# A change to a kernel

A Trainium2 kernel in raw Bass. Each change is traced through the code before it is run; then its result is given, and at the end why.

## The inputs

From the reference program:

~~~python
kernel_name = 'mk_gnn_preln_d4_gnn_r8_5c3e33'
~~~

The reference program's inputs, by name, type and shape:

~~~text
x: float32 [12500, 64]
src: int32 [212500]
dst: int32 [212500]
edge_type_65: int32 [212500]
edge_weight: float32 [212500]
edge_weight_n2: float32 [212500]
L0_gnn_W: float32 [2, 65, 64, 64]
L0_gnn_root: float32 [2, 64, 64]
L0_gnn_bias: float32 [2, 64]
L0_gnn_res_W: float32 [2, 64, 64]
L0_gnn_res_b: float32 [2, 64]
L1_gnn_W: float32 [64, 64]
L1_gnn_b: float32 [64]
L1_gnn_deg_coeff: float32 [2]
L1_gnn_coeff_param: float32 [3]
L1_gnn_scale_param: float32 [1]
L2_gnn_W: float32 [64]
L2_gnn_a: float32 [128]
L3_gnn_W: float32 [64, 64]
L3_gnn_b: float32 [64]
~~~

## The kernel

This version passes the check below. Parts that the changes do not touch are left out, as marked.

~~~python
from contextlib import ExitStack
import concourse.bass as bass
from concourse import mybir
ALU = mybir.AluOpType
ACT = mybir.ActivationFunctionType
AX = mybir.AxisListType
F32 = mybir.dt.float32
BF16 = mybir.dt.bfloat16
I32 = mybir.dt.int32
U16 = mybir.dt.uint16
ENG = mybir.EngineType
P = 128
D = 64
N = 12500
NB = -(-N // P)
NLAST = N - (NB - 1) * P
E = 212500
# ... lines 18 to 31 stand in the diff
        self.now = 0
    def up(self, by=1):
        self.now += by
        return by
def cast_rows(ap, n):
    return ap.broadcast_to([n, ap.shape[1]])
class Signals:
# ... lines 39 to 42 left out
    def new(self, name):
        self.held.append(self.nc.alloc_semaphore(name))
        return self.held[-1]
# ... lines 46 to 49 left out
signals = Signals()
class Step:
    def __init__(self, g, slot, half):
        self.g, self.slot, self.half = g, slot, half
# ... lines 54 to 59 left out
    def first(self):
        return isinstance(self.g, int) and self.g == 0
# ... lines 62 to 81 left out
def wait_positive(eng, sem, value):
    if isinstance(value, int) and value <= 0:
        return
    eng.wait_ge(sem, value)
def load_blocks(nc, engine, row, g, width=WIDE):
    _, values = nc.values_load_multi_w_load_instructions(
        row[:, bass.ds(g * G, G)], engines=[engine], min_val=0, max_val=(NB - 1) * width,
        skip_runtime_bounds_check_because="the row is clipped to the last block when it is made")
    return values
def edge_pass(nc, name, kind, c, rec, f_index, f_local, acc, aw, table=None, tw=0,
              own=None, ow=0, own_row=None, acc_row=None, beside=None):
# ... lines 93 to 101 left out
        def sb(n, shape, dt=F32):
            return ctx.enter_context(nc.sbuf_tensor(f"{name}_{n}", shape, dt))
# ... lines 104 to 108 left out
        sums = [ps(f"sums{s}", [P, banks, 512]) for s in range(2)]
# ... lines 110 to 161 left out
                def _(pool):
                    beside["pool"](pool)
# ... lines 164 to 290 left out
                        dve.tensor_scalar(small[:, 4, :], small[:, 3, :], 0.0, c["coeff"][:, 0:1], ALU.max, ALU.mult).then_inc(weighed, 1)
                        dve.tensor_scalar(small[:, 5, :], small[:, 3, :], 0.0, c["coeff"][:, 1:2], ALU.min, ALU.mult).then_inc(weighed, 1)
# ... lines 293 to 333 left out
    halves = (slice(0, NB // 2), slice(NB // 2, NB))
    with ExitStack() as ctx:
        stat = ctx.enter_context(nc.sbuf_tensor(f"{name}_stat", [P, 3, NB], F32))
        done = signals.new(f"{name}_done")
# ... lines 338 to 343 left out
            def _(act):
                for k, half in enumerate(halves):
                    act.wait_ge(done, 3 + k)
                    nc.scalar.activation(tmp[:, half, 0:D], h[:, half, :], ACT.Square).then_inc(squared, 1)
                act.wait_ge(done, 7)
                nc.scalar.activation(stat[:, 1, :], stat[:, 1, :], ACT.Sqrt).then_inc(rooted, 1)
# ... lines 350 to 368 left out
def times_weights(nc, name, c, h, w2, f, consume, k):
    pairs = NB // 2
    with ExitStack() as ctx:
# ... lines 372 to 376 left out
        copied, turned, turned_out, product, used, copy_turn = (
            signals.new(f"{name}_{n}") for n in names)
        with nc.Block() as block:
            @block.scalar
            def _(act):
# ... lines 382 to 386 left out
                def step(s):
# ... lines 388 to 390 left out
                    nc.scalar.copy(ht[s.slot][:, :], tp[s.slot][:, 0:P]).then_inc(turned_out, 1)
                over_pairs(act, step)
            @block.tensor
            def _(pe):
                def step(s):
                    pe.wait_ge(copied, s.g + 1)
# ... lines 397 to 399 left out
                    wait_positive(pe, used, (s.g - 1) * k)
# ... lines 401 to 406 left out
            def _(dve):
                def step(s):
# ... lines 409 to 446 stand in the diff
        "turned": signals.new(f"{name}_turned"),
        "fed": signals.new(f"{name}_fed"),
# ... lines 449 to 451 left out
    buf = [ctx.enter_context(nc.sbuf_tensor(f"{name}_buf{s}", [P, 2, YW], F32))[:, :, :] for s in range(YB - 2)]
    buf += [spare[:, k * 2 * YW:(k + 1) * 2 * YW].rearrange("p (b w) -> p b w", b=2) for k in range(2)]
    tp = ctx.enter_context(nc.psum_tensor(f"{name}_tp", [P, 2, 2, P], BF16))
    out = [ctx.enter_context(nc.psum_tensor(f"{name}_out{s}", [P, 2, 512], F32)) for s in range(2)]
    turned_out = signals.new(f"{name}_turned_out")
# ... lines 457 to 465 stand in the diff
        def transposes(s):
# ... lines 467 to 472 left out
        def step(s):
            if not s.last(1, pairs):
                transposes(s.next())
# ... lines 476 to 484 stand in the diff
                    mm = pe.matmul(o, other, w13[:, at], start=False, stop=True)
# ... lines 486 to 488 left out
    def act_program(act, feed=None):
        def turn_out(s):
            act.wait_ge(turned, s.g + 1)
            wait_positive(act, product, (s.g - 1) * YC)
            nc.scalar.copy(ht[s.slot][:, :, :, :], tp[:, :, :, :]).then_inc(turned_out, 1)
        def step(s):
# ... lines 495 to 498 left out
            for q in range(YC):
# ... lines 500 to 506 stand in the diff
        turn_out(Step(0, 0, 0))
        over_pairs(act, step)
    def sp_program(sp):
        def step(s):
# ... lines 511 to 525 stand in the diff
                    a, b = half * (NB // 2), (half + 1) * (NB // 2)
                    sp.dma_start(table.rearrange("(b p) d -> p b d", p=P)[:, a:b, :], tile[:, a:b, :]).then_inc(stored, 16)
                sp.wait_ge(stored, 32)
def make_records(nc, c, src, dst, etype, ew, ew2, deg_coeff, rec_a, rec_b, key_a, key_b, falls, scratch):
    with ExitStack() as ctx:
        def sb(n, shape, dt=F32):
            return ctx.enter_context(nc.sbuf_tensor(f"rec_{n}", shape, dt))
        def sem(n):
            return signals.new(f"rec_{n}")
        s_i, d_i, t_i = (scratch[0:EP, k * EC:(k + 1) * EC].bitcast(I32) for k in range(3))
        n_i = sb("whole", [EP, EC], I32)
        w1, w2 = sb("w1", [EP, EC]), sb("w2", [EP, EC])
        dc = sb("dc", [P, 2])
        neg = sb("neg", [EP, EC])
        after = sb("after", [EP, 1], I32)
        loaded, done, exps = sem("loaded"), sem("done"), sem("exps")
        ra, rb = rec_a[0:EP, 0:EC, :], rec_b[0:EP, 0:EC, :]
        n = Count()
        with nc.Block() as block:
            @block.sync
            def _(sp):
                for to, of in ((s_i, src), (d_i, dst), (t_i, etype), (w1, ew), (w2, ew2)):
                    sp.dma_start(to[:, :], of.rearrange("(p c) -> p c", c=EC)).then_inc(loaded, 16)
                sp.dma_start(dc[:, :], cast_rows(deg_coeff.rearrange("(a d) -> a d", a=1), P)).then_inc(loaded, 16)
                with nc.allow_non_contiguous_dma(reason="one value of each partition, once"):
                    sp.dma_start(after[0:EP - 1, :], dst.rearrange("(p c) -> p c", c=EC)[1:EP, 0:1]).then_inc(loaded, 16)
            @block.vector
            def _(dve):
# ... lines 554 to 556 left out
                dve.wait_ge(loaded, 112)
# ... lines 558 to 560 left out
                done_all()
                dve.tensor_tensor(neg[:, :], neg[:, :], w2[:, :], ALU.min).then_inc(done, n.up())
# ... lines 563 to 569 stand in the diff
                done_all()
                dve.tensor_reduce(falls[:, 0:1], rb[:, 0:EC - 1, 3], AX.X, ALU.add).then_inc(done, n.up())
# ... lines 572 to 576 left out
                dve.tensor_single_scalar(n_i[:, :], s_i[:, :], P - 1, ALU.bitwise_and).then_inc(done, n.up())
# ... lines 578 to 581 left out
                dve.tensor_single_scalar(n_i[:, :], s_i[:, :], 7, ALU.logical_shift_right).then_inc(done, n.up())
                done_all()
                dve.tensor_copy(key_b[:, :], n_i[:, :]).then_inc(done, n.up())
                dve.tensor_tensor(rb[:, :, 3], s_i[:, :], d_i[:, :], ALU.not_equal).then_inc(done, n.up())
# ... lines 586 to 594 left out
            def _(act):
                act.wait_ge(done, 4)
                nc.scalar.activation(neg[:, :], neg[:, :], ACT.Exp).then_inc(exps, 1)
                act.wait_ge(exps, 1)
                nc.scalar.activation(neg[:, :], neg[:, :], ACT.Ln, bias=1.0).then_inc(exps, 1)
class Chain:
    def __init__(self, name):
        self.sem, self.now = signals.new(name), 0
    def wait(self, eng):
        wait_positive(eng, self.sem, self.now)
    def up(self, by=1):
        self.now += by
        return by
def count_blocks(dve, c, t, key, k):
    before = k.now
# ... lines 610 to 619 left out
    before = k.now
# ... lines 621 to 639 left out
        dve.tensor_scalar(t["after"][0:NB, :], t["iota_t"][0:NB, q * QT:(q + 1) * QT], t["end_col"][0:NB, :], None,
                          ALU.is_ge).then_inc(compared, 1)
# ... lines 642 to 653 left out
        def sb(n, shape, dt=F32):
            return ctx.enter_context(nc.sbuf_tensor(f"begin_{n}", shape, dt))
        whole, last_i = sb("whole", [P, NB], I32), sb("last_i", [P, NB], I32)
        first, last, ends, some = (sb(n, [P, NB]) for n in ("first", "last", "ends", "some"))
# ... lines 658 to 662 left out
        stored, counted, prefixed, compared, tiled, chose, found, iotas = (
            signals.new(f"begin_{n}") for n in
            ("stored", "counted", "prefixed", "compared", "tiled", "chose", "found", "iotas"))
        with nc.Block() as block:
            @block.sync
            def _(sp):
                tail = (NT + 1) * P - E
                sp.dma_start(lin[0:E, :].rearrange("(p c) f -> p (c f)", c=EC),
                             rec_a[0:EP, 0:EC, :].rearrange("p c f -> p (c f)")).then_inc(stored, 16)
                sp.dma_start(lin[E:(NT + 1) * P, :].rearrange("(p r) f -> p (r f)", r=2), pad[0:tail // 2, 0:8]).then_inc(stored, 16)
                sp.wait_ge(stored, 32)
            @block.gpsimd
            def _(pool):
                pool.iota(t["iota_t"], [[1, TC * P]], base=0, channel_multiplier=0,
                          allow_small_or_imprecise_dtypes=True).then_inc(iotas, 1)
                pool.iota(number[:, :], [[P, TC]], base=0, channel_multiplier=1,
                          allow_small_or_imprecise_dtypes=True).then_inc(iotas, 1)
# ... lines 680 to 692 left out
                dve.memset(t["ones_e"], 1.0).then_inc(k.sem, k.up())
# ... lines 694 to 738 left out
def order_a_by_scatter(nc, c, t, key_a, place, rec_a, lin, unsorted, before_row, start_row):
# ... lines 740 to 746 left out
    def places(dve):
        dve.tensor_tensor(t["base"][0:EP, :], start_row[0:EP, :], before_row[0:EP, :], ALU.add).then_inc(k.sem, k.up())
        k.wait(dve)
        dve.tensor_scalar(t["base"][0:EP, :], t["base"][0:EP, :], -1.0, None, ALU.add).then_inc(k.sem, k.up())
        k.wait(dve)
        find_places(dve, c, t, key_a, place, k, turn)
        k.wait(dve)
        dve.tensor_copy(t["whole"], place).then_inc(k.sem, k.up())
    with nc.Block() as block:
        @block.vector
        def _(dve):
            if_unsorted(dve, places)
    with ExitStack() as moving:
        act_s, pool_s = scatter_records(nc, moving, "move_a", rec_a, t["whole"], lin, 0, EC // SC)
        with nc.Block() as block:
            @block.scalar
            def _(act):
                if_unsorted(act, act_s)
# ... lines 765 to 771 stand in the diff
        tp = [ctx.enter_context(nc.psum_tensor(f"items_tp{s}", [P, 4, P], F32)) for s in range(2)]
        read = [signals.new(f"items_read{s}") for s in range(TC)]
        turned, taken, named = (signals.new(f"items_{n}") for n in ("turned", "taken", "named"))
        rows = lin.rearrange("(t e) f -> t (e f)", e=P)
        with nc.Block() as block:
            @block.gpsimd
            def _(pool):
                for q in range(TC):
                    pool.indirect_dma_start(got[:, q, :], None, rows,
                                            bass.IndirectOffsetOnAxis(ap=item[:, q:q + 1], axis=0)).then_inc(read[q], 16)
            @block.tensor
            def _(pe):
                for q in range(TC):
                    pe.wait_ge(read[q], 16)
                    wait_positive(pe, taken, q - 1)
                    fields = got[:, q, :].rearrange("p (e f) -> p e f", f=4)
                    for f in range(4):
                        mm = pe.transpose(tp[q % 2][:, f, :], fields[:, :, f], c["ident"][:, :])
                    mm.then_inc(turned, 1)
            @block.scalar
            def _(act):
                for q in range(TC):
                    act.wait_ge(turned, q + 1)
                    n = min(P, TT - q * P)
                    nc.scalar.copy(rec_a[:, q * P:q * P + n, :], tp[q % 2][:, :, 0:n].rearrange("p f t -> p t f")).then_inc(taken, 1)
            @block.vector
            def _(dve):
                dve.wait_ge(taken, TC)
                dve.scalar_tensor_tensor(out=rec_a[:, :, 2], in0=tiles_a[:, :], scalar=-float(P), in1=rec_a[:, :, 2],
# ... lines 801 to 807 stand in the diff
        count_blocks(dve, c, t, key, k)
        k.wait(dve)
        dve.sem_inc(m["counted"], 1)
        dve.wait_ge(m["prefixed"], 1)
        dve.tensor_scalar(t["tiles_i"][:, :], counts_ps[:, 1, 0:NB], float(P - 1), None, ALU.add).then_inc(k.sem, k.up())
        k.wait(dve)
        dve.tensor_single_scalar(t["tiles_i"][:, :], t["tiles_i"][:, :], 7, ALU.logical_shift_right).then_inc(k.sem, k.up())
        k.wait(dve)
        dve.tensor_copy(t["tiles"][:, :], t["tiles_i"][:, :]).then_inc(k.sem, k.up())
        k.wait(dve)
        dve.tensor_tensor_scan(t["ends"][:, :], c["ones"][:, 0:NB], t["tiles"][:, :], 0.0, ALU.mult, ALU.add).then_inc(k.sem, k.up())
        k.wait(dve)
        dve.tensor_tensor(t["base"][:, :], t["ends"][:, :], t["tiles"][:, :], ALU.subtract).then_inc(k.sem, k.up())
        k.wait(dve)
        dve.tensor_scalar(t["base"][:, :], t["base"][:, :], float(P), -1.0, ALU.mult, ALU.add).then_inc(k.sem, k.up())
        k.wait(dve)
        dve.tensor_tensor(t["base"][0:EP, :], t["base"][0:EP, :], counts_ps[0:EP, 0, 0:NB], ALU.add).then_inc(k.sem, k.up())
# ... lines 825 to 828 left out
        dve.tensor_copy(t["whole"], place).then_inc(k.sem, k.up())
        k.wait(dve)
        dve.tensor_single_scalar(place_i, t["whole"], P - 1, ALU.bitwise_and).then_inc(k.sem, k.up())
# ... lines 832 to 844 left out
    at = [ctx.enter_context(nc.sbuf_tensor(f"{name}_at{s}", [EP, SC], I32)) for s in range(2)]
# ... lines 846 to 849 left out
        copy = eng.copy if eng.engine == ENG.Activation else eng.tensor_copy
# ... lines 851 to 870 left out
    whole = ctx.enter_context(nc.sbuf_tensor(f"{name}_whole", [P, 2, D], F32))
    split, turn = signals.new(f"{name}_split"), signals.new(f"{name}_feed_turn")
    K = 6
# ... lines 874 to 900 left out
        width = pad.shape[1]
        rows = table.rearrange("(p t) f -> p (t f)", p=P)
        with nc.Block() as block:
            @block.sync
            def _(sp):
                for k in range(TT * 4 // width):
                    sp.dma_start(rows[:, k * width:(k + 1) * width], pad[:, :]).then_inc(filled, 16)
                sp.wait_ge(filled, TT * 4 // width * 16)
def load_order(nc, name, table, rec):
    with ExitStack() as ctx:
        loaded = signals.new(f"{name}_loaded")
        with nc.Block() as block:
            @block.sync
            def _(sp):
                sp.dma_start(rec[:, :, :].rearrange("p t f -> p (t f)"),
                             table.rearrange("(p t) f -> p (t f)", p=P)).then_inc(loaded, 16)
                sp.wait_ge(loaded, 16)
def in_a_row(nc, name, ops):
    with ExitStack() as ctx:
        done = signals.new(f"{name}_done")
        with nc.Block() as block:
            @block.vector
            def _(dve):
                for k, (who, op) in enumerate(ops):
                    if who == "v":
                        wait_positive(dve, done, k)
                        op().then_inc(done, 1)
            @block.scalar
            def _(act):
                for k, (who, op) in enumerate(ops):
                    if who == "a":
                        wait_positive(act, done, k)
                        op().then_inc(done, 1)
def gnn_kernel(nc, x, src, dst, edge_type_65, edge_weight, edge_weight_n2, L0_gnn_W, L0_gnn_root, L0_gnn_bias,
               L0_gnn_res_W, L0_gnn_res_b, L1_gnn_W, L1_gnn_b, L1_gnn_deg_coeff, L1_gnn_coeff_param,
# ... lines 936 to 942 stand in the diff
    with ExitStack() as ctx:
        def sb(n, shape, dt=F32):
            return ctx.enter_context(nc.sbuf_tensor(n, shape, dt))
        h = sb("h", [P, NB * D])
        rec_a = sb("rec_a", [P, TT, 4])
        rec_b = sb("rec_b", [P, TT, 4])
        acc = sb("acc", [P, NB * WIDE])
        tab = sb("tab", [P, NB * WIDE])
        tiles_a = sb("tiles_a", [P, TT], I32)
        tiles_b = sb("tiles_b", [P, TT], I32)
        c = {n: sb(n, [P, P]) for n in ("ident", "iota", "lower", "ones")}
        c["ident_b"] = sb("ident_b", [P, P], BF16)
# ... lines 955 to 961 stand in the diff
                   (("b_cos", D), ("w_att", D), ("a_att", 2 * D), ("b_out", D), ("cp", 3), ("sp", 1))}
        pad_a, pad_b = sb("pad_a", [P, 176]), sb("pad_b", [P, 176])
        acc3 = acc[:, :].rearrange("p (b w) -> p b w", w=WIDE)
        tab3 = tab[:, :].rearrange("p (b w) -> p b w", w=WIDE)
        h3 = h[:, :].rearrange("p (b d) -> p b d", d=D)
        with ExitStack() as inner:
            col = inner.enter_context(nc.sbuf_tensor("col", [P, 1], F32))
            loaded, made, cleared, iotas = (signals.new(n) for n in
                                            ("c_loaded", "c_made", "c_cleared", "c_iotas"))
            with nc.Block() as block:
                @block.gpsimd
                def _(pool):
                    pool.iota(c["iota"][:, :], [[1, P]], base=0, channel_multiplier=0,
                              allow_small_or_imprecise_dtypes=True).then_inc(iotas, 1)
                    pool.iota(col[:, :], [[1, 1]], base=0, channel_multiplier=1,
                              allow_small_or_imprecise_dtypes=True).then_inc(iotas, 1)
# ... lines 978 to 991 left out
                def _(sp):
                    n = Count()
                    def load(to, of):
                        sp.dma_start(to, of).then_inc(loaded, n.up(16))
                    sp.wait_ge(cleared, 1)
                    load(h3[:, 0:NB - 1, :], x[0:(NB - 1) * P, :].rearrange("(b p) d -> p b d", p=P))
# ... lines 998 to 1006 stand in the diff
                    for l in range(2):
                        load(biases[l][:, 0:D], cast_rows(L0_gnn_bias[l:l + 1, :], P))
# ... lines 1009 to 1012 left out
                    sp.wait_ge(loaded, n.now)
        cp, sc = rows_of["cp"], rows_of["sp"]
        in_a_row(nc, "coefficients", [
# ... lines 1016 to 1025 left out
            ("v", lambda: v.tensor_scalar(coeff[:, 6:7], sc[:, :], 0.0, None, ALU.max)),
            ("v", lambda: v.tensor_tensor(coeff[:, 3:4], coeff[:, 6:7], coeff[:, 7:8], ALU.add)),
# ... lines 1028 to 1054 stand in the diff
            "is_b": is_b, "ones_e": ones_e, "rank": acc[0:EP, 2 * EC:3 * EC],
            "whole": tab[0:EP, 0:EC].bitcast(I32), "whole2": tab[0:EP, EC:2 * EC].bitcast(I32),
# ... lines 1057 to 1063 stand in the diff
                                      ("base", [P, NB], F32), ("count", [EP, NB], F32), ("diag", [P, NB], F32),
                                      ("end_col", [P, 1], F32), ("after", [P, QT], F32)):
                    t[n_] = inner.enter_context(nc.sbuf_tensor(f"sort_{n_}", shape, dt))
                counts_ps = inner.enter_context(nc.psum_tensor("counts_ps", [P, 2, 512], F32))
                with ExitStack() as first:
                    falls = first.enter_context(nc.sbuf_tensor("falls", [EP, 2], F32))
                    unsorted = first.enter_context(nc.sbuf_tensor("unsorted", [P, 1], I32))
                    item = first.enter_context(nc.sbuf_tensor("item", [P, TC], I32))
                    before_row, start_row = (first.enter_context(nc.sbuf_tensor(n_, [P, NB], F32)) for n_ in ("before_row", "start_row"))
                    make_records(nc, c, src, dst, edge_type_65, edge_weight, edge_weight_n2, L1_gnn_deg_coeff,
                                 rec_a, rec_b, key_a, key_b, falls, tab)
# ... lines 1075 to 1092 stand in the diff
                        def _(pool):
                            pool_y(pool)
                        @block.sync
                        def _(sp):
                            sp_y(sp)
                        @block.scalar
                        def _(act):
                            act_y(act)
                        @block.tensor
                        def _(pe):
                            pe_b(pe, pe_y)
                        @block.vector
                        def _(dve):
                            dve_b(dve)
                signals.clear()
            with ExitStack() as moving:
                stage_s, pool_s = scatter_records(nc, moving, "move_b0", rec_b, place_b.bitcast(I32), order_b, 0, BESIDE_COUNT)
                edge_pass(nc, "count", "count", c, rec_a, 0, 2, acc, R, acc_row=tiles_a[32:33, :],
                          beside={"act": stage_s, "pool": pool_s})
            in_a_row(nc, "counts", [
                ("v", lambda: v.tensor_reduce(inv_deg[:, :], acc3[:, :, 0:R], AX.X, ALU.add)),
                ("v", lambda: v.tensor_scalar(s_src[:, :], inv_deg[:, :], 1.0, None, ALU.max)),
                ("a", lambda: a.activation(s_src[:, :], s_src[:, :], ACT.Sqrt)),
# ... lines 1116 to 1122 stand in the diff
            row_a, row_b = tiles_a[32:33, :], tiles_b[32:33, :]
            edge_pass(nc, "typed0", "typed", c, rec_a, 0, 2, acc, D, table=typed_table, tw=D, own=tab, ow=R,
                      own_row=row_a, acc_row=row_a)
# ... lines 1126 to 1144 stand in the diff
                feed_turn = signals.new("y1_feed_turn")
                def feed(act, s):
# ... lines 1147 to 1150 left out
                    for n_, of in enumerate((acc, tab)):
                        of = of[:, bass.ds(s.g * P, P)].bitcast(BF16).rearrange("p (b w) -> p b w", w=P)
                        ins = act.copy(pair[:, :, n_, :], of)
                    ins.then_inc(y["fed"], 1)
                with nc.Block() as block:
                    @block.sync
                    def _(sp):
                        sp_y(sp)
                    @block.scalar
                    def _(act):
                        act_y(act, feed)
                    @block.tensor
                    def _(pe):
                        pe_y(pe)
# ... lines 1165 to 1170 stand in the diff
        load_order(nc, "load_b", order_b, rec_b)
# ... lines 1172 to 1174 left out
        xt = sb("xt", [P, NB * D])
        x3 = xt[:, :].rearrange("p (b d) -> p b d", d=D)
        with ExitStack() as inner:
            cleared, loaded = (signals.new(n) for n in ("x_cleared", "x_loaded"))
            with nc.Block() as block:
                @block.vector
                def _(dve):
                    dve.memset(xt[:, (NB - 1) * D:NB * D], 0.0).then_inc(cleared, 1)
                @block.sync
                def _(sp):
                    sp.wait_ge(cleared, 1)
# ... lines 1186 to 1192 stand in the diff
            return ap.unsqueeze(2).broadcast_to([P, NB, n])
        signals.clear()
        normalize(nc, "norm1", x3, h3, acc3)
        with ExitStack() as inner:
            def consume(dve, s, res, used):
                to = tab[:, bass.ds(s.g * (2 * WIDE), 2 * WIDE)].rearrange("p (b w) -> p b w", w=WIDE)[:, :, 0:D]
                dve.tensor_tensor(to, res, rows_of["b_cos"][:, :].unsqueeze(1).broadcast_to([P, 2, D]), ALU.add).then_inc(used, 1)
# ... lines 1200 to 1206 left out
        store_table(nc, "cos_table", tab3, node_table, WIDE)
# ... lines 1208 to 1217 stand in the diff
        in_a_row(nc, "att_begin", [
# ... lines 1219 to 1228 left out
        in_a_row(nc, "att_end", [
            ("v", lambda: v.tensor_scalar(acc3[:, :, D], acc3[:, :, D], 1e-37, None, ALU.max)),
            ("v", lambda: v.reciprocal(s_src[:, :], acc3[:, :, D])),
# ... lines 1232 to 1239 stand in the diff
        normalize(nc, "norm3", x3, h3, acc3)
# ... lines 1241 to 1265 stand in the diff
            with nc.Block() as block:
                @block.sync
                def _(sp):
                    sp.dma_start(out[0:(NB - 1) * P, :].rearrange("(b p) d -> p b d", p=P), x3[:, 0:NB - 1, :]).then_inc(stored, 16)
                    sp.dma_start(out[(NB - 1) * P:N, :], x3[0:NLAST, NB - 1, :]).then_inc(stored, 16)
                    sp.wait_ge(stored, 32)
# ... lines 1272 to 1289 left out
~~~

## The check

Each version is built for the chip and then run in the instruction-level simulator with its race detector on. The run must end, and the outputs must be finite and agree with the reference within bounds. A version can fail by a data race, a semaphore race, a deadlock, NaN or inf, wrong values, a read of memory that it has not written, or a refusal by the build. The simulator fills memory that was never written with NaN and refuses most reads of bytes that still belong to an earlier tile.

## Change 1, to the kernel above

~~~diff
--- before.py
+++ after.py
@@ -18,14 +18,15 @@
 EP = 125
 EC = E // EP
 R = 65
+RT = R + 2
 G = 8
 NG = -(-((E + NB * (P - 1)) // P) // (2 * G)) * 2
 TT = NG * G
 NT = -(-E // P)
 TC = -(-TT // P)
 WIDE = D + 4
+SC = 25
 BESIDE_COUNT = 42
-SC = 25
 LN_EPS = 1e-5
 class Count:
     def __init__(self):
@@ -409,38 +410,52 @@
                     dve.wait_ge(product, s.g + 1)
                     consume(dve, s, out[s.slot][:, :, 0:f], used)
                 over_pairs(dve, step)
-YW = 416
-YC = R * D // YW
+YW = 7 * D
+YC = -(-RT * D // YW)
 YB = 4
-assert YW * YC == R * D and YC % 2 == 0 and 2 * YC % YB == 0
-def split_weights(nc, name, w, parts):
-    HT = -(-R // 2)
+assert YC % 2 == 0 and 2 * YC % YB == 0
+def split_weights(nc, name, w, root, res, parts, first=None):
+    HT = -(-RT // 4)
     with ExitStack() as ctx:
-        tile = ctx.enter_context(nc.sbuf_tensor(f"{name}_whole", [P, HT * D], F32))
-        loaded, done = signals.new(f"{name}_loaded"), signals.new(f"{name}_done")
+        tile = [ctx.enter_context(nc.sbuf_tensor(f"{name}_whole{s}", [P, HT * D], F32)) for s in range(2)]
+        loaded = [signals.new(f"{name}_loaded{s}") for s in range(2)]
+        done, copied = signals.new(f"{name}_done"), signals.new(f"{name}_copied")
         w11, w22, w13 = parts
-        halves = ((0, HT), (HT, R))
+        pieces = [(k, k % 2, k * HT, min((k + 1) * HT, RT)) for k in range(4)]
+        assert pieces[3][2] < R
+        K = 4
         with nc.Block() as block:
             @block.sync
             def _(sp):
-                for k, (a, b) in enumerate(halves):
-                    wait_positive(sp, done, 5 * k)
+                for k, s, a, b in pieces:
+                    if k >= 2:
+                        sp.wait_ge(done, K * (k - 1))
+                    types = min(b, R) - a
                     for to in (0, D):
-                        sp.dma_start(tile[to:to + D, 0:(b - a) * D].rearrange("k (r o) -> k r o", r=b - a),
-                                     w[a:b].rearrange("r k o -> k r o")).then_inc(loaded, 16)
+                        sp.dma_start(tile[s][to:to + D, 0:types * D].rearrange("k (r o) -> k r o", r=types),
+                                     w[a:a + types].rearrange("r k o -> k r o")).then_inc(loaded[s], 16)
+                        if b == RT:
+                            sp.dma_start(tile[s][to:to + D, types * D:(types + 1) * D], root).then_inc(loaded[s], 16)
+                            sp.dma_start(tile[s][to:to + D, (types + 1) * D:(types + 2) * D], res).then_inc(loaded[s], 16)
+            @block.scalar
+            def _(act):
+                for k, s, a, b in pieces:
+                    act.wait_ge(done, K * k + 1)
+                    nc.scalar.copy(w13[0:D, a * D:b * D], w11[0:D, a * D:b * D]).then_inc(copied, 1)
             @block.vector
             def _(dve):
-                for k, (a, b) in enumerate(halves):
-                    at, of = slice(a * D, b * D), slice(0, (b - a) * D)
-                    dve.wait_ge(loaded, 32 * (k + 1))
-                    dve.tensor_copy(w11[:, at], tile[:, of]).then_inc(done, 1)
-                    dve.wait_ge(done, 5 * k + 1)
-                    dve.tensor_copy(w13[0:D, at], w11[0:D, at]).then_inc(done, 1)
-                    dve.tensor_tensor(tile[:, of], tile[:, of], w11[:, at], ALU.subtract).then_inc(done, 1)
-                    dve.wait_ge(done, 5 * k + 3)
-                    dve.tensor_copy(w22[:, at], tile[:, of]).then_inc(done, 1)
-                    dve.wait_ge(done, 5 * k + 4)
-                    dve.tensor_tensor(w13[D:P, at], tile[D:P, of], w22[D:P, at], ALU.subtract).then_inc(done, 1)
+                if first is not None:
+                    first(dve)
+                for k, s, a, b in pieces:
+                    at, whole = slice(a * D, b * D), tile[s][:, 0:(b - a) * D]
+                    dve.wait_ge(loaded[s], 32 * (k // 2 + 1) + (64 if b == RT else 0))
+                    dve.tensor_copy(w11[:, at], whole).then_inc(done, 1)
+                    dve.wait_ge(done, K * k + 1)
+                    dve.tensor_tensor(whole, whole, w11[:, at], ALU.subtract).then_inc(done, 1)
+                    dve.wait_ge(done, K * k + 2)
+                    dve.tensor_copy(w22[:, at], whole).then_inc(done, 1)
+                    dve.wait_ge(done, K * k + 3)
+                    dve.tensor_tensor(w13[D:P, at], whole[D:P, :], w22[D:P, at], ALU.subtract).then_inc(done, 1)
 def typed_rows(nc, ctx, name, c, parts, table, spare):
     y = {
         "pair": [ctx.enter_context(nc.sbuf_tensor(f"{name}_pair{s}", [P, 2, 2, P], BF16)) for s in range(2)],
@@ -457,9 +472,11 @@
     product = signals.new(f"{name}_product")
     taken = signals.new(f"{name}_taken")
     stored = [signals.new(f"{name}_stored{s}") for s in range(YB)]
-    dram = table.rearrange("(b p r) d -> p b (r d)", p=P, r=R)
+    dram = table.rearrange("(b p r) d -> p b (r d)", p=P, r=RT)
     pairs = NB // 2
     w11, w22, w13 = parts
+    def columns(q):
+        return slice(q * YW, min((q + 1) * YW, RT * D))
     def buffer_of(s, q):
         return (s.slot * YC + q) % YB, (s.slot * YC + q) // YB
     def pe_program(pe):
@@ -476,9 +493,9 @@
             pe.wait_ge(turned_out, s.g + 1)
             for q in range(YC):
                 wait_positive(pe, taken, s.g * YC + (q - 1))
-                at = slice(q * YW, (q + 1) * YW)
+                at = columns(q)
                 for j in range(2):
-                    o = out[q % 2][:, j, 0:YW]
+                    o = out[q % 2][:, j, 0:at.stop - at.start]
                     first, other = ht[s.slot][:, j, 0, :], ht[s.slot][:, j, 1, :]
                     pe.matmul(o, first, w11[:, at], start=True, stop=False)
                     pe.matmul(o, first, w22[:, at], start=False, stop=False)
@@ -500,7 +517,8 @@
                 b, uses = buffer_of(s, q)
                 wait_positive(act, stored[b], s.half * (16 * (2 * YC // YB)) + 16 * uses)
                 act.wait_ge(product, s.g * YC + (q + 1))
-                nc.scalar.copy(buf[b], out[q % 2][:, :, 0:YW]).then_inc(taken, 1)
+                w = columns(q).stop - columns(q).start
+                nc.scalar.copy(buf[b][:, :, 0:w], out[q % 2][:, :, 0:w]).then_inc(taken, 1)
         if feed is not None:
             feed(act, Step(0, 0, 0))
             feed(act, Step(1, 1, 0))
@@ -511,15 +529,20 @@
             for q in range(YC):
                 b, _ = buffer_of(s, q)
                 sp.wait_ge(taken, s.g * YC + (q + 1))
-                sp.dma_start(dram[:, bass.ds(s.g * 2, 2), q * YW:(q + 1) * YW], buf[b]).then_inc(stored[b], 16)
+                at = columns(q)
+                sp.dma_start(dram[:, bass.ds(s.g * 2, 2), at], buf[b][:, :, 0:at.stop - at.start]).then_inc(stored[b], 16)
         over_pairs(sp, step)
         for b in range(YB):
             sp.wait_ge(stored[b], 16 * -(-(pairs * YC - b) // YB))
     return y, pe_program, act_program, sp_program
-def store_table(nc, name, tile, table, width):
+def store_table(nc, name, tile, table, width, beside=None):
     with ExitStack() as ctx:
         stored = signals.new(f"{name}_stored")
         with nc.Block() as block:
+            if beside is not None:
+                @block.vector
+                def _(dve):
+                    beside()
             @block.sync
             def _(sp):
                 for half in range(2):
@@ -563,7 +586,7 @@
                 dve.tensor_copy(ra[:, :, 1], s_i[:, :]).then_inc(done, n.up())
                 dve.tensor_copy(ra[:, :, 2], d_i[:, :]).then_inc(done, n.up())
                 dve.tensor_copy(ra[:, :, 3], t_i[:, :]).then_inc(done, n.up())
-                dve.scalar_tensor_tensor(out=ra[:, :, 0], in0=s_i[:, :], scalar=float(R), in1=t_i[:, :],
+                dve.scalar_tensor_tensor(out=ra[:, :, 0], in0=s_i[:, :], scalar=float(RT), in1=t_i[:, :],
                                          op0=ALU.mult, op1=ALU.add).then_inc(done, n.up())
                 dve.tensor_tensor(rb[:, 0:EC - 1, 3], d_i[:, 0:EC - 1], d_i[:, 1:EC], ALU.is_gt).then_inc(done, n.up())
                 dve.tensor_tensor(falls[0:EP - 1, 1:2], d_i[0:EP - 1, EC - 1:EC], after[0:EP - 1, :], ALU.is_gt).then_inc(done, n.up())
@@ -765,7 +788,7 @@
             @block.gpsimd
             def _(pool):
                 if_unsorted(pool, pool_s)
-def read_items(nc, c, lin, item, rec_a, tiles_a, beta):
+def read_items(nc, c, lin, item, rec_a, tiles_a):
     K = TC * 4
     with ExitStack() as ctx:
         got = ctx.enter_context(nc.sbuf_tensor("items", [P, TC, P * 4], F32))
@@ -801,7 +824,7 @@
                                          op0=ALU.mult, op1=ALU.add).then_inc(named, 1)
                 dve.wait_ge(named, 1)
                 dve.tensor_scalar(tiles_a[32:64, :], tiles_a[32:64, :], float(WIDE), None, ALU.mult).then_inc(named, 1)
-def order_b_places(nc, block, dve_first, c, t, key, place, tiles_b, counts_ps, m):
+def order_b_places(nc, dve_first, c, t, key, place, tiles_b, counts_ps, m):
     k = m["chain"]
     def dve_program(dve):
         dve_first(dve)
@@ -936,7 +959,7 @@
                L1_gnn_scale_param, L2_gnn_W, L2_gnn_a, L3_gnn_W, L3_gnn_b, out):
     signals.start(nc)
     v, a = nc.vector, nc.scalar
-    typed_table = nc.dram_tensor("typed_table", [NB * P * R, D], F32).ap()
+    typed_table = nc.dram_tensor("typed_table", [NB * P * RT, D], F32).ap()
     node_table = nc.dram_tensor("node_table", [NB * P, WIDE], F32).ap()
     lin_a = nc.dram_tensor("lin_a", [(NT + 1) * P, 4], F32).ap()
     order_b = nc.dram_tensor("order_b", [P * TT, 4], F32).ap()
@@ -955,7 +978,6 @@
         c["coeff"] = coeff = sb("coeff", [P, 8])
         s_src = sb("s_src", [P, NB])
         inv_deg = sb("inv_deg", [P, NB])
-        root_res = [sb(f"root_res{l}", [P, 2 * D]) for l in range(2)]
         biases = [sb(f"biases{l}", [P, 2 * D]) for l in range(2)]
         w_cos, w_out = sb("w_cos", [P, D]), sb("w_out", [P, D])
         rows_of = {n: sb(n, [P, k]) for n, k in
@@ -998,9 +1020,6 @@
                     load(h3[0:NLAST, NB - 1, :], x[(NB - 1) * P:N, :])
                     for half in range(2):
                         at = slice(half * D, half * D + D)
-                        for l in range(2):
-                            load(root_res[l][at, 0:D], L0_gnn_root[l])
-                            load(root_res[l][at, D:2 * D], L0_gnn_res_W[l])
                         load(w_cos[at, :], L1_gnn_W)
                         with nc.allow_non_contiguous_dma(reason="a small transposed weight, once"):
                             load(w_out[at, :], L3_gnn_W.rearrange("o k -> k o"))
@@ -1028,27 +1047,45 @@
         ])
         normalize(nc, "norm0", h3, h3, acc3)
         def relational_end(l, x_tile=None):
+            BP = -(-NB // 4)
+            pieces = [(k, k % 2, slice(k * BP, min((k + 1) * BP, NB))) for k in range(4)]
+            K = 3 if x_tile is None else 4
             with ExitStack() as inner:
-                part = [inner.enter_context(nc.sbuf_tensor(f"part{l}_{s}", [P, 2, 2 * D], F32)) for s in range(2)]
-                K = 5 if x_tile is not None else 4
-                def consume(dve, s, res, used):
-                    b = part[s.slot]
-                    dve.tensor_tensor(b[:, :, :], res, biases[l][:, :].unsqueeze(1).broadcast_to([P, 2, 2 * D]),
-                                      ALU.add).then_inc(used, 1)
-                    dve.wait_ge(used, s.g * K + 1)
-                    sums = acc[:, bass.ds(s.g * (2 * WIDE), 2 * WIDE)].rearrange("p (b w) -> p b w", w=WIDE)[:, :, 0:D]
-                    dve.tensor_tensor(b[:, :, 0:D], b[:, :, 0:D], sums, ALU.add).then_inc(used, 1)
-                    dve.wait_ge(used, s.g * K + 2)
-                    dve.tensor_scalar(b[:, :, :], b[:, :, :], 0.0, None, ALU.max).then_inc(used, 1)
-                    dve.wait_ge(used, s.g * K + 3)
-                    to = (h if x_tile is None else x_tile)[:, bass.ds(s.g * (2 * D), 2 * D)].rearrange("p (b d) -> p b d", d=D)
-                    if x_tile is None:
-                        dve.tensor_tensor(to, b[:, :, 0:D], b[:, :, D:2 * D], ALU.add).then_inc(used, 1)
-                    else:
-                        dve.tensor_tensor(to, to, b[:, :, 0:D], ALU.add).then_inc(used, 1)
-                        dve.wait_ge(used, s.g * K + 4)
-                        dve.tensor_tensor(to, to, b[:, :, D:2 * D], ALU.add).then_inc(used, 1)
-                times_weights(nc, f"rel{l}", c, h, root_res[l], 2 * D, consume, K)
+                part = [inner.enter_context(nc.sbuf_tensor(f"part{l}_{s}", [P, BP, 2 * D], F32)) for s in range(2)]
+                loaded = [signals.new(f"rel{l}_loaded{s}") for s in range(2)]
+                done, cut = signals.new(f"rel{l}_done"), signals.new(f"rel{l}_cut")
+                products = typed_table.rearrange("(b p r) d -> p b (r d)", p=P, r=RT)
+                with nc.Block() as block:
+                    @block.sync
+                    def _(sp):
+                        for k, s, at in pieces:
+                            if k >= 2:
+                                sp.wait_ge(done, K * (k - 1))
+                            sp.dma_start(part[s][:, 0:at.stop - at.start, :], products[:, at, R * D:RT * D]).then_inc(loaded[s], 16)
+                    @block.scalar
+                    def _(act):
+                        for k, s, at in pieces:
+                            act.wait_ge(done, K * k + 1)
+                            res = part[s][:, 0:at.stop - at.start, D:2 * D]
+                            nc.scalar.activation(res, res, ACT.Relu).then_inc(cut, 1)
+                    @block.vector
+                    def _(dve):
+                        for k, s, at in pieces:
+                            n = at.stop - at.start
+                            both = part[s][:, 0:n, :]
+                            root, res = both[:, :, 0:D], both[:, :, D:2 * D]
+                            dve.wait_ge(loaded[s], 16 * (k // 2 + 1))
+                            dve.tensor_tensor(both, both, biases[l][:, :].unsqueeze(1).broadcast_to([P, n, 2 * D]),
+                                              ALU.add).then_inc(done, 1)
+                            dve.wait_ge(done, K * k + 1)
+                            dve.tensor_tensor(root, root, acc3[:, at, 0:D], ALU.add).then_inc(done, 1)
+                            dve.wait_ge(done, K * k + 2)
+                            dve.wait_ge(cut, k + 1)
+                            dve.scalar_tensor_tensor(out=h3[:, at, :] if x_tile is None else root, in0=root, scalar=0.0, in1=res,
+                                                     op0=ALU.max, op1=ALU.add).then_inc(done, 1)
+                            if x_tile is not None:
+                                dve.wait_ge(done, K * k + 3)
+                                dve.tensor_tensor(x_tile[:, at, :], x_tile[:, at, :], root, ALU.add).then_inc(done, 1)
         accb = acc[0:EP, :].bitcast(BF16)
         key_a, key_b, is_b, ones_e = (accb[:, k * EC:(k + 1) * EC] for k in range(4))
         t = {
@@ -1057,7 +1094,7 @@
             "iota_t": tab[:, 2 * EC:2 * EC + TC * P],
         }
         with ExitStack() as sort:
-            spare = sort.enter_context(nc.sbuf_tensor("spare", [P, TT], F32))
+            spare = sort.enter_context(nc.sbuf_tensor("spare", [P, max(TT, 4 * YW)], F32))
             place_b = sort.enter_context(nc.sbuf_tensor("place_b", [EP, EC], F32))[:, :]
             with ExitStack() as inner:
                 for n_, shape, dt in (("tiles_i", [P, NB], I32), ("tiles", [P, NB], F32), ("ends", [P, NB], F32),
@@ -1075,18 +1112,18 @@
                     order_a_begins(nc, c, t, key_a, falls, rec_a, lin_a, pad_a, tiles_a, item, unsorted, counts_ps,
                                    before_row, start_row)
                     order_a_by_scatter(nc, c, t, key_a, spare[0:EP, 0:EC], rec_a, lin_a, unsorted, before_row, start_row)
-                    read_items(nc, c, lin_a, item, rec_a, tiles_a, None)
+                    read_items(nc, c, lin_a, item, rec_a, tiles_a)
                 fill_order(nc, "order_b", order_b, pad_b)
                 signals.clear()
                 with ExitStack() as first:
-                    parts = [first.enter_context(nc.sbuf_tensor(f"y0_{n_}", [P, R * D], BF16)) for n_ in ("w11", "w22", "w13")]
-                    split_weights(nc, "w0", L0_gnn_W[0], parts)
+                    parts = [first.enter_context(nc.sbuf_tensor(f"y0_{n_}", [P, RT * D], BF16)) for n_ in ("w11", "w22", "w13")]
+                    split_weights(nc, "w0", L0_gnn_W[0], L0_gnn_root[0], L0_gnn_res_W[0], parts)
                     y, pe_y, act_y, sp_y = typed_rows(nc, first, "y0", c, parts, typed_table, spare=spare)
                     pool_y = feed_by_pool(nc, first, "y0", h, y)
                     m = {n_: signals.new(f"sort_b_{n_}") for n_ in ("counted", "prefixed", "compared", "tiled", "turn")}
                     m["chain"] = chain = Chain("sort_b_steps")
                     dve_b, pe_b = order_b_places(
-                        nc, None, lambda dve: dve.memset(t["ones_e"], 1.0).then_inc(chain.sem, chain.up()),
+                        nc, lambda dve: dve.memset(t["ones_e"], 1.0).then_inc(chain.sem, chain.up()),
                         c, t, key_b, place_b, tiles_b, counts_ps, m)
                     with nc.Block() as block:
                         @block.gpsimd
@@ -1116,7 +1153,7 @@
                 ("v", lambda: v.tensor_scalar(inv_deg[:, :], inv_deg[:, :], 0.0, None, ALU.is_gt)),
                 ("v", lambda: v.reciprocal(s_src[:, :], s_src[:, :])),
                 ("v", lambda: v.tensor_tensor(inv_deg[:, :], inv_deg[:, :], s_src[:, :], ALU.mult)),
-                ("v", lambda: v.memset(tab[:, :], 0.0)),
+                ("v", lambda: v.memset(tab3[:, :, R:WIDE], 0.0)),
                 ("v", lambda: v.tensor_scalar(acc3[:, :, 0:R], acc3[:, :, 0:R], 1.0, None, ALU.max)),
                 ("v", lambda: v.reciprocal(tab3[:, :, 0:R], acc3[:, :, 0:R])),
             ])
@@ -1126,19 +1163,18 @@
             relational_end(0)
             signals.clear()
             h12, h31 = (v_[:, 0:NB * D].bitcast(BF16).rearrange("p (b w) -> p b w", w=P) for v_ in (acc, tab))
-            in_a_row(nc, "split", [
-                ("v", lambda: v.tensor_copy(h12[:, :, 0:D], h3)),
-                ("v", lambda: v.tensor_tensor(h3, h3, h12[:, :, 0:D], ALU.subtract)),
-                ("v", lambda: v.tensor_copy(h12[:, :, D:P], h3)),
-                ("v", lambda: v.tensor_tensor(h3, h3, h12[:, :, D:P], ALU.subtract)),
-                ("v", lambda: v.tensor_copy(h31[:, :, 0:D], h3)),
-                ("v", lambda: v.tensor_copy(h31[:, :, D:P], h12[:, :, 0:D])),
-                ("v", lambda: v.tensor_tensor(h3, h3, h12[:, :, D:P], ALU.add)),
-                ("v", lambda: v.tensor_tensor(h3, h3, h12[:, :, 0:D], ALU.add)),
-            ])
+            split = Chain("split_steps")
+            def split_h(dve):
+                for op in (lambda: v.tensor_copy(h12[:, :, 0:D], h3),
+                           lambda: v.tensor_tensor(h3, h3, h12[:, :, 0:D], ALU.subtract),
+                           lambda: v.tensor_copy(h12[:, :, D:P], h3),
+                           lambda: v.tensor_tensor(h31[:, :, 0:D], h3, h12[:, :, D:P], ALU.subtract),
+                           lambda: v.tensor_copy(h31[:, :, D:P], h12[:, :, 0:D])):
+                    split.wait(dve)
+                    op().then_inc(split.sem, split.up())
             with ExitStack() as second:
-                parts = [second.enter_context(nc.sbuf_tensor(f"y1_{n_}", [P, R * D], BF16)) for n_ in ("w11", "w22", "w13")]
-                split_weights(nc, "w1", L0_gnn_W[1], parts)
+                parts = [second.enter_context(nc.sbuf_tensor(f"y1_{n_}", [P, RT * D], BF16)) for n_ in ("w11", "w22", "w13")]
+                split_weights(nc, "w1", L0_gnn_W[1], L0_gnn_root[1], L0_gnn_res_W[1], parts, first=split_h)
                 y, pe_y, act_y, sp_y = typed_rows(nc, second, "y1", c, parts, typed_table, spare=spare)
                 stage_s, pool_s = scatter_records(nc, second, "move_b1", rec_b, place_b.bitcast(I32), order_b,
                                                   BESIDE_COUNT, EC // SC - BESIDE_COUNT)
@@ -1165,6 +1201,8 @@
                     @block.vector
                     def _(dve):
                         stage_s(dve)
+                        split.wait(dve)
+                        dve.tensor_tensor(h3, h3, h12[:, :, 0:D], ALU.add).then_inc(split.sem, split.up())
                     @block.gpsimd
                     def _(pool):
                         pool_s(pool)
@@ -1186,7 +1224,7 @@
                     sp.dma_start(x3[:, 0:NB - 1, :], x[0:(NB - 1) * P, :].rearrange("(b p) d -> p b d", p=P)).then_inc(loaded, 16)
                     sp.dma_start(x3[0:NLAST, NB - 1, :], x[(NB - 1) * P:N, :]).then_inc(loaded, 16)
                     sp.wait_ge(loaded, 32)
-        relational_end(1, xt)
+        relational_end(1, x3)
         def rows(ap, n):
             return ap.unsqueeze(1).broadcast_to([P, NB, n])
         def cols(ap, n):
@@ -1208,10 +1246,10 @@
         edge_pass(nc, "cosine", "cosine", c, rec_b, 0, 1, acc, D, table=node_table, tw=WIDE, own=tab, ow=R,
                   own_row=row_b, acc_row=row_b)
         in_a_row(nc, "cos_end", [
-            ("v", lambda: v.tensor_scalar(tab3[:, :, 0:D], tab3[:, :, 0:D], coeff[:, 2:3], None, ALU.mult)),
-            ("v", lambda: v.tensor_tensor(acc3[:, :, 0:D], acc3[:, :, 0:D], tab3[:, :, 0:D], ALU.add)),
-            ("v", lambda: v.tensor_scalar(acc3[:, :, 0:D], acc3[:, :, 0:D], coeff[:, 3:4], None, ALU.mult)),
-            ("v", lambda: v.tensor_tensor(x3, x3, acc3[:, :, 0:D], ALU.add)),
+            ("v", lambda: v.scalar_tensor_tensor(out=acc3[:, :, 0:D], in0=tab3[:, :, 0:D], scalar=coeff[:, 2:3],
+                                                 in1=acc3[:, :, 0:D], op0=ALU.mult, op1=ALU.add)),
+            ("v", lambda: v.scalar_tensor_tensor(out=x3, in0=acc3[:, :, 0:D], scalar=coeff[:, 3:4], in1=x3,
+                                                 op0=ALU.mult, op1=ALU.add)),
         ])
         signals.clear()
         normalize(nc, "norm2", x3, h3, acc3)
@@ -1232,8 +1270,8 @@
             ("v", lambda: v.tensor_tensor(acc3[:, :, 0:D], acc3[:, :, 0:D], cols(s_src[:, :], D), ALU.mult)),
             ("v", lambda: v.tensor_scalar(h3, acc3[:, :, 0:D], 0.0, None, ALU.min)),
             ("a", lambda: a.activation(h3, h3, ACT.Exp)),
-            ("v", lambda: v.tensor_scalar(h3, h3, -1.0, None, ALU.add)),
-            ("v", lambda: v.scalar_tensor_tensor(out=h3, in0=acc3[:, :, 0:D], scalar=0.0, in1=h3, op0=ALU.max, op1=ALU.add)),
+            ("v", lambda: v.tensor_scalar(acc3[:, :, 0:D], acc3[:, :, 0:D], 0.0, None, ALU.max)),
+            ("v", lambda: v.scalar_tensor_tensor(out=h3, in0=h3, scalar=-1.0, in1=acc3[:, :, 0:D], op0=ALU.add, op1=ALU.add)),
             ("v", lambda: v.tensor_tensor(x3, x3, h3, ALU.add)),
         ])
         signals.clear()
@@ -1241,25 +1279,24 @@
         in_a_row(nc, "prop_begin", [
             ("v", lambda: v.tensor_tensor(tab3[:, :, 0:D], h3, cols(inv_deg[:, :], D), ALU.mult)),
         ])
-        store_table(nc, "prop_table", tab3, node_table, WIDE)
+        store_table(nc, "prop_table", tab3, node_table, WIDE,
+                    beside=lambda: v.tensor_tensor(x3, x3, rows(rows_of["b_out"][:, :], D), ALU.add))
         edge_pass(nc, "prop0", "plain", c, rec_a, 1, 2, acc, D, table=node_table, tw=WIDE, acc_row=row_a)
         signals.clear()
         in_a_row(nc, "prop_mid", [
             ("v", lambda: v.tensor_tensor(acc3[:, :, 0:D], acc3[:, :, 0:D], cols(inv_deg[:, :], D), ALU.mult)),
-            ("v", lambda: v.tensor_tensor(h3, h3, acc3[:, :, 0:D], ALU.add)),
             ("v", lambda: v.tensor_tensor(tab3[:, :, 0:D], acc3[:, :, 0:D], cols(inv_deg[:, :], D), ALU.mult)),
         ])
-        store_table(nc, "prop_table2", tab3, node_table, WIDE)
+        store_table(nc, "prop_table2", tab3, node_table, WIDE,
+                    beside=lambda: v.tensor_tensor(h3, h3, acc3[:, :, 0:D], ALU.add))
         edge_pass(nc, "prop1", "plain", c, rec_a, 1, 2, acc, D, table=node_table, tw=WIDE, acc_row=row_a)
         in_a_row(nc, "prop_end", [
             ("v", lambda: v.tensor_tensor(acc3[:, :, 0:D], acc3[:, :, 0:D], cols(inv_deg[:, :], D), ALU.mult)),
             ("v", lambda: v.tensor_tensor(h3, h3, acc3[:, :, 0:D], ALU.add)),
-            ("v", lambda: v.tensor_scalar(h3, h3, 0.3, None, ALU.mult)),
-            ("v", lambda: v.tensor_tensor(x3, x3, rows(rows_of["b_out"][:, :], D), ALU.add)),
         ])
         def consume(dve, s, res, used):
             to = xt[:, bass.ds(s.g * (2 * D), 2 * D)].rearrange("p (b d) -> p b d", d=D)
-            dve.tensor_tensor(to, to, res, ALU.add).then_inc(used, 1)
+            dve.scalar_tensor_tensor(out=to, in0=res, scalar=0.3, in1=to, op0=ALU.mult, op1=ALU.add).then_inc(used, 1)
         times_weights(nc, "prop", c, h, w_out, D, consume, 1)
         with ExitStack() as inner:
             stored = signals.new("out_stored")
~~~

### Trace

1. Hunks in order:
 - RT=67 added. YW goes 416→448 and YC is recomputed.
 - `split_weights`: four pieces, two tiles, root and res appended, ACT does the `w13[0:D]` copy, `first` hook.
 - `typed_rows`: `columns(q)`, narrower last chunk.
 - `store_table`: `beside` on DVE.
 - Record field 0 uses RT, and `typed_table` grows. `root_res` and its loads are removed.
 - `relational_end` reads the products from DRAM with `loaded`, `done`, `cut`.
 - `spare` widened; partial memset of `tab3`; split steps shortened and the restore moved into the y1 block.
 - `relational_end(1, x3)`; fused ops in cos_end, att_end, prop_*, and 0.3 in `consume`.

2. Chunks. RT*D = 4288, and 4288/448 rounds up to 10 = YC, as before, so both assertions hold. q=0 covers 0:448, q=4 covers 1792:2240, q=9 covers 4032:4288 (256 wide). 448 fp32 is 1792 bytes, inside one 2 KiB bank. PE, ACT and SP all use the width from `columns(q)`, so no chunk reads unwritten PSUM or buffer columns. The counts for `taken`, `stored` and `product` depend only on YC=10, which is unchanged. The final wait still covers 49*10=490 chunks.

3. Spare. `(E+NB*127)//128` = 1757, NG=220, TT=1760. The two borrowed buffers end at 4*448 = 1792, past 1760. `max(TT, 4 * YW)` allocates exactly 1792, which closes it.

4. `split_weights`. HT=17 gives pieces 0:17, 17:34, 34:51, 51:67. For k=3, `types` = 65-51 = 14, with root at tile columns 14*64 and res at 15*64; together 16 rows = b-a. `loaded[0]`: 32, then 64. `loaded[1]`: 32 for k=1, then six DMAs add 96, total 128; DVE waits 32*2+64 = 128. Could k=3's DMAs satisfy the k=1 wait early? SP issues them after `done>=8`, which lies behind DVE's wait of 32. Likewise k=2 waits for `done>=4`, the last read of tile 0. No shared-count race.

5. ACT's copy. It waits `done >= 4k+1`, reached by the w11 copy of piece k. Values 1, 5, 9, 13 match four DVE increments per piece, issued on a strict FIFO. ACT writes `w13[0:D]`, DVE writes `w13[D:P]`: different partitions. Both only read w11 of that piece, while later DVE writes hit other columns. DVE waits at 4k+1, 4k+2, 4k+3 guard each read-after-write. Nobody waits on `copied`; the only consumers are in a later Block, as for the final DVE write.

6. Algebra of the appended weights. Left factor (h1,h2) with w11 and w22, and (h3,h1) with w13, give the same terms for r=65 and 66 as for the types. Root and res have the orientation `k o` in which they were loaded before. Nearly fp32 precision remains. Index: 12499*67+64 = 837497, below 2^24 and below 98*128*67 rows. Writer, gather and `products` all use r=RT.

7. `relational_end`. BP=25: pieces 0:25, 25:50, 50:75, 75:98. `R*D:RT*D` is 4160:4288, 128 columns, matching part. For l=0 K=3: bias add →3k+1, root+sums →3k+2, combine →3k+3. ACT's relu waits 3k+1, and DVE waits `cut>=k+1` before reading res. While ACT rewrites D:2D, DVE touches 0:D only. SP reuses slot 0 at `done>=3`, behind the combine, which itself is behind `cut`. For l=1 K=4: reuse waits for `done>=4`, after the add that reads root. The formula relu(root+bias+sum)+relu(res+b) equals the removed one.

8. Who writes the products first? Layer 0: the y0 block, from normalized h, with SP waiting all `stored` before it ends. The y1 block overwrites the table only after `relational_end(0)` has loaded it. Layer 1 products come from h after layer 0, the value the removed `rel1` multiplied.

9. Split. Chain: h1=bf16(h); h3=h-h1; h2=bf16(h3); h31 low = h3-h2; h31 high = h1. Each op waits for the preceding value 0..4. Residual h3 keeps h-h1, so the later `h3 + h1` restores h. Does anyone read h3 in the y1 block? The feed reads `acc` and `tab`; DVE alone updates h3, after `split.wait(dve)` at 5. No `signals.clear()` falls between creation and last use. The feed's reads of h12 coincide with DVE reads only.

10. Partial memset. R:WIDE is columns 65..67; the next ops write 0:R in full. Every tab column is written, under in_a_row's waits.

11. `beside`. In prop_table DVE updates x3 while SP reads tab. In prop_table2 DVE reads acc and writes h3, again while SP reads tab. Can the next edge pass clear acc before this unsignalled add has read it? The op stands in a Block that ends before the edge pass; Block ends are also what order the unwaited last writes of step 5. The next reader of x3 or h3 is also in a later Block.

12. Fused ops. cos_end: tab*c2+acc, then acc*c3+x3, the same. att_end: exp is in h3, acc becomes max(acc,0), then (h3-1)+acc is the same ELU. prop: 0.3 scales the product instead of h, which is linear; b_out was added earlier outside that factor, as before. `consume` has one PSUM input and one SBUF input, legal for VectorE by the Trainium skill's PSUM page.

13. Space in y0, bytes per partition: h 25088, records 56320, acc and tab 53312, tiles 14080, constants, rows, pads about 7360; sum about 156160. Add spare 7168, place_b 6800, six sort tiles 2352, parts 25728: 198208. Pair and ht 4096, two bufs 7168, feed whole 512: 209984, plus `after` of QT*4. The limit from the SBUF page is 224-16 KiB, about 208 KiB. QT is in a left-out line, so the total cannot be finished. Against the passing code the growth is 768+128+512-1024 = 384 bytes, with 3008 left before `after`. Split stage: 198208+8704 = 206912. `relational_end(1)`: 156160+25088+25600 = 206848. Both fit.

14. Weighing. No race, count mismatch or value change emerged. The riskiest new access is DVE's read of res after ACT's in-place relu, closed by `dve.wait_ge(cut, k + 1)`. The remaining doubt is the y0 space total, whose growth is only 384 bytes. The forecast is a pass.

Verdict before the run: it passes the check (chance of passing: 84 in 100).

### Result

The version passed the check.

## Why change 1 passed

A near version read memory that it had not written, or went out of bounds:

~~~text
RuntimeError: Attempt to read data for sbuf tensor tab (id: 10) accessed memory that's partially uninitialized
~~~

From that version to this one:

~~~diff
--- before.py
+++ after.py
@@ -26,6 +26,6 @@
 TC = -(-TT // P)
 WIDE = D + 4
+SC = 25
 BESIDE_COUNT = 42
-SC = 25
 LN_EPS = 1e-5
 class Count:
@@ -789,5 +789,5 @@
             def _(pool):
                 if_unsorted(pool, pool_s)
-def read_items(nc, c, lin, item, rec_a, tiles_a, beta):
+def read_items(nc, c, lin, item, rec_a, tiles_a):
     K = TC * 4
     with ExitStack() as ctx:
@@ -825,5 +825,5 @@
                 dve.wait_ge(named, 1)
                 dve.tensor_scalar(tiles_a[32:64, :], tiles_a[32:64, :], float(WIDE), None, ALU.mult).then_inc(named, 1)
-def order_b_places(nc, block, dve_first, c, t, key, place, tiles_b, counts_ps, m):
+def order_b_places(nc, dve_first, c, t, key, place, tiles_b, counts_ps, m):
     k = m["chain"]
     def dve_program(dve):
@@ -1113,5 +1113,5 @@
                                    before_row, start_row)
                     order_a_by_scatter(nc, c, t, key_a, spare[0:EP, 0:EC], rec_a, lin_a, unsorted, before_row, start_row)
-                    read_items(nc, c, lin_a, item, rec_a, tiles_a, None)
+                    read_items(nc, c, lin_a, item, rec_a, tiles_a)
                 fill_order(nc, "order_b", order_b, pad_b)
                 signals.clear()
@@ -1124,5 +1124,5 @@
                     m["chain"] = chain = Chain("sort_b_steps")
                     dve_b, pe_b = order_b_places(
-                        nc, None, lambda dve: dve.memset(t["ones_e"], 1.0).then_inc(chain.sem, chain.up()),
+                        nc, lambda dve: dve.memset(t["ones_e"], 1.0).then_inc(chain.sem, chain.up()),
                         c, t, key_b, place_b, tiles_b, counts_ps, m)
                     with nc.Block() as block:
@@ -1154,5 +1154,6 @@
                 ("v", lambda: v.reciprocal(s_src[:, :], s_src[:, :])),
                 ("v", lambda: v.tensor_tensor(inv_deg[:, :], inv_deg[:, :], s_src[:, :], ALU.mult)),
-                    ("v", lambda: v.tensor_scalar(acc3[:, :, 0:R], acc3[:, :, 0:R], 1.0, None, ALU.max)),
+                ("v", lambda: v.memset(tab3[:, :, R:WIDE], 0.0)),
+                ("v", lambda: v.tensor_scalar(acc3[:, :, 0:R], acc3[:, :, 0:R], 1.0, None, ALU.max)),
                 ("v", lambda: v.reciprocal(tab3[:, :, 0:R], acc3[:, :, 0:R])),
             ])
~~~

The easiest place to break was `tab`. Change 1 drops the full `v.memset(tab[:, :], 0.0)` and clears only the columns that the later reciprocal leaves out. `WIDE` is 68 and `R` is 65, so `v.reciprocal(tab3[:, :, 0:R], acc3[:, :, 0:R])` writes columns 0 to 64 of each block. `v.memset(tab3[:, :, R:WIDE], 0.0)` writes 65 to 67. Together they cover all 98 blocks on all 128 partitions.

The near version has no memset of `tab` there, and its message says that a read of `tab` was partially uninitialized. Of the differing lines, the memset is the only one that writes `tab`; the others drop unused arguments, move a constant or re-indent the unchanged `tensor_scalar` on `acc3`. Earlier scratch use does not stand in for it: the printed views end at column 2*1700 + 14*128 = 5192 of 6664, so block 97's last three columns, 6661 to 6663, lie beyond them.

The message does not name the reader. Likely it is a transfer of whole blocks, such as `store_table`, which reads `tile[:, a:b, :]`.

The deciding rule comes from the check and the message: for most reads, the bytes that are read must first have been written, and must not still belong to an earlier tile.

Among what closes the other new reads are `dve.wait_ge(cut, k + 1)`, the per-slot `loaded` waits and the widened `spare`.

On a chip. No chip run of this version is shown, and a pass in the simulator leaves that open.

The trace in hindsight. The forecast was right. Step 10 decided it: it splits each block into 0:R and R:WIDE and finds both written. It never asks who reads columns 65 to 67, and step 14 ranks the `cut` wait above this access, so the real risk was closed only briefly.

Step 13 is false in "3008 left before `after`": the sum omits `end_col`, `[P, 1]` F32, 4 bytes, so less than 3008 remain. The split-stage sum omits `end_col` and `after` as well; step 13's other sums recount correctly. The pass settles its open space doubt for the build.

Step 13 rested on the unseen `QT`, and on left-out lines for `ht` and the feed. Steps 5 and 11 rested on Block ends as an ordering, which no printed line shows; the pass agrees with them in the simulator only.

To carry over. When a full memset of a padded tile is narrowed or removed, check that the remaining writes cover every column, padding included, that a later whole-block read or store can touch.
